# A change to a kernel

A Trainium2 kernel in raw Bass. Each change is traced through the code before it is run; then its result is given, and at the end why.

## The inputs

From the reference program:

~~~python
kernel_name = 'mk_decoder_postln_d1_seqx_r4_8301c0'
~~~

The reference program's inputs, by name, type and shape:

~~~text
x: float32 [2, 1024, 256]
ctx_1024: float32 [2, 77, 256]
mask_SxS2_bf1: bool [1024, 77]
L0_attn_w_qkv: float32 [256, 768]
L0_attn_w_proj: float32 [256, 256]
L0_xattn_Wq: float32 [256, 256]
L0_xattn_bq: float32 [256]
L0_xattn_Wk: float32 [256, 256]
L0_xattn_bk: float32 [256]
L0_xattn_Wv: float32 [256, 256]
L0_xattn_bv: float32 [256]
L0_xattn_Wo: float32 [256, 256]
L0_xattn_bo: float32 [256]
L0_ffn_w1_w: float32 [1024, 256]
L0_ffn_w1_s: float32 [1024]
L0_ffn_w2_w: float32 [1024, 256]
L0_ffn_w2_s: float32 [1024]
L0_ffn_h1_w: float32 [1024, 1024]
L0_ffn_h1_s: float32 [1024]
L0_ffn_h2_w: float32 [1024, 1024]
L0_ffn_h2_s: float32 [1024]
L0_ffn_w3_w: float32 [256, 1024]
L0_ffn_w3_s: float32 [256]
~~~

## The kernel

This version passes the check below. Parts that the changes do not touch are left out, as marked.

~~~python
from contextlib import ExitStack
import numpy as np
import concourse.bass as bass
from concourse import mybir
F32 = mybir.dt.float32
F32R = mybir.dt.float32r
BF16 = mybir.dt.bfloat16
U8 = mybir.dt.uint8
U16 = mybir.dt.uint16
I32 = mybir.dt.int32
ALU = mybir.AluOpType
ACT = mybir.ActivationFunctionType
AXX = mybir.AxisListType.X
P = 128
BATCH, T, D, H, HID, CTX = 2, 1024, 256, 16, 1024, 77
DH = D // H
NT = T // P
KD = D // P
KH = HID // P
NP = H // 2
# ... lines 21 to 25 left out
CP = CTX + 1
CHUNK = 512
NC = T // CHUNK
SCALE = DH ** -0.5
EPS = 1e-5
NEG = -3.0e38
V_LAG = 5
QKBUF = 5
# ... lines 34 to 39 left out
UNITS = [(hh, qt, half) for qt in range(NT) for half in range(1 + qt // 4) for hh in (1, 0)]
NU = len(UNITS)
STEPS = [(g, c, kb) for g in range(NG) for c in range(NC) for kb in range(4 * c + 4)]
LAST = len(STEPS)
NS = LAST // NG
CHUNKS = [(g, c) for g, c, kb in STEPS if kb == 0]
CHUNK_END = [1 + max(s for s in range(LAST) if STEPS[s][:2] == gc) for gc in CHUNKS]
def on_diagonal(s):
    return STEPS[s][2] >= 4 * STEPS[s][1]
def pair_base(p):
    return NS * (p // 2) - (7 if p % 2 == 0 else 1)
def stage_step(p):
    return pair_base(p) - 13
def turn_step(p, i):
    return pair_base(p) - 12 + i
def max_step(p, u):
    return pair_base(p) - 8 + u // 4
def rows_step(p):
    return pair_base(p) - 2
def y_step(n):
    return CHUNK_END[n] + 1
FIRST_STEP = stage_step(0)
FINAL_STEP = y_step(2 * NG - 1)
def check_step(n):
    return FIRST_STEP + 1 + n
NORM_STEP = y_step(2 * NG - 2) + 1
S_END = FINAL_STEP + 1
ROUNDS = []
for _s in range(FIRST_STEP, FINAL_STEP + 1):
    ROUNDS += [("turn", p, i) for p in range(NP) for i in range(4) if turn_step(p, i) == _s]
    ROUNDS += [("rows", p, 0) for p in range(NP) if rows_step(p) == _s]
    ROUNDS += [("y", n, 0) for n in range(2 * NG) if y_step(n) == _s]
    if _s == 0:
        EARLY = len(ROUNDS)
ROUND_AT = {r: n for n, r in enumerate(ROUNDS)}
XG = NG // 2
XN = NT * XG
XTURN, XVALUES, XY = 1, 2, 2 * XG
X_NORM = XY + 1
FFN_STEP = XN + 1
# ... lines 80 to 85 stand in the diff
    lags = {"yt": (0, 0), "proj": (1, 1), "xt": (3, 3), "q": (4, None)}
    return [(what, k, t) for what, lag in lags.items() for k, t in first if lag[k] is not None and first[k, t] + lag[k] == s]
PER = dict(
    x_t_in0=16, x_t_in1=16, ctx_in=64, x_in=16, rows_in0=64 * NG, rows_in1=64 * NG,
# ... lines 90 to 96 stand in the diff
    q_hi=NT, q_lo=NT, xunit_mm=XN, xmax_red=XN, xsub=XN, xturn_mm=XN, xexp_done=XN, xav_done=XN, xy_evac=NT, xy_mm=NT, xy_norm=2 * NT,
    o_mul=NT, o_add=NT, o_stats=NT, o_aggr=NT, o_eps=NT, o_rstd=NT, o_done=NT,
    f_mm=36 * NC, f_act=24 * NC, f_gate=KH * NC, f_hi=24 * NC, f_lo=24 * NC,
)
A_BANKS = (0, 1, 2)
S_BANKS = (3, 4, 5)
LATE_S_BANKS = (2, 3, 4, 5)
Y_BANK, R_BANK = 6, 7
QK_BANKS = ((2, 3), (0, 1))
V_BANKS = ((4, 5), (6, 7))
CTX_BANKS = ((0, 1), (6, 7))
FLAG_BANK = 5
FIRST_UNITS = (2 * NU, sum(max_step(p, u) < 0 for p in range(NP) for u in range(NU)))
SHARED = (6, 2)
assert LATE_SCORE % len(S_BANKS) == 0
XUNIT_PAIR, XTURN_PAIR = 1, 2
F_BANKS = (2, 3, 4, 5)
NORM_BANKS = {"yt": 0, "xt": 0, "proj": 1, "q": 1}
def norm_before(what, k, t):
    uses = [u for name, steps in (("S", S_END), ("X", X_END)) for s in range(steps) for which in (("yt", "proj"), ("xt", "q"))
            for u in norm_stages(name, s) if u[0] in which]
    uses = [u for u in uses[:uses.index((what, k, t))] if NORM_BANKS[u[0]] == NORM_BANKS[what]]
    return uses[-1] if uses else None
GROUPS = [(c, layer, m) for c in range(NC)
          for layer, m in [(w, m) for m in range(KH) for w in ("w1", "w2")] + [("h1", m) for m in range(KH)]
          + [("h2", m) for m in range(KH)] + [("w3", i) for i in range(4)]]
PER_CHUNK = len(GROUPS) // NC
ALONE = 56
SLOTS = [("X", 0, s) for s in range(FFN_STEP, X_END)] + [("Q", 1, t) for t in range(NT + V_LAG)] + \
        [("S", 1, s) for s in range(FIRST_STEP, S_END)] + [("X", 1, s) for s in range(X_END)] + [("F", 1, j) for j in range(ALONE)]
SLOT_AT = {slot: n for n, slot in enumerate(SLOTS)}
END_SLOT = len(SLOTS) + 4
PLAN = [
    (0, 0, ("w1", "w2"), ("X", 0, FFN_STEP), ("X", 0, X_END - 1)),
    (0, 0, ("h1",), ("Q", 1, 0), ("Q", 1, 5)),
    (0, 0, ("h2",), ("Q", 1, 6), ("Q", 1, 11)),
    (0, 0, ("w3",), ("Q", 1, 12), ("S", 1, -20)),
    (0, 1, ("w1", "w2"), ("S", 1, -19), ("S", 1, -16)),
    (0, 1, ("h1",), ("S", 1, -15), ("S", 1, -10)),
    (0, 1, ("h2",), ("S", 1, -9), ("S", 1, -4)),
# ... lines 137 to 146 left out
def products_in_order(groups):
    last = KH - 1
    work = []
    for n, (layer, m) in groups:
        if layer in ("w1", "w2"):
            work += [(n, i) for i in range(4)]
        elif m == 0:
            work += [(n + j, i) for j in range(2) for i in range(2 * last)]
            work += [(n + j, i) for j in range(2) for i in range(2 * last, 2 * KH)]
        elif m >= 2:
# ... lines 157 to 185 left out
def decoder_layer(nc, a):
    with ExitStack() as ctx:
        def sb(name, shape, dt):
            return ctx.enter_context(nc.sbuf_tensor(name, shape, dt))
# ... lines 190 to 199 left out
        ident = sb("ident", [P, P], F32)
        ident_bf = sb("ident_bf", [P, P], BF16)
        causal_bf = sb("causal_bf", [P, CHUNK], BF16)
        ones = sb("ones", [P, 1], F32)
        minus_half = sb("minus_half", [P, 1], F32)
        xmask_bias = sb("xmask_bias", [P, NT, CP], BF16)
        kx_blocks = [sb(f"kx_blocks_{n}", [P, KD, 4, CP], F32R) for n in ("hi", "lo")]
        xmax = sb("xmax", [P, 2, 2, 4], F32)
        vx = sb("vx", [P, VROW], F32)
        low_sums = sb("low_sums", [P, PIECES], F32)
        low_max = sb("low_max", [P, 1], F32)
        low_any = sb("low_any", [1, 1], I32)
        max_raw = sb("max_raw", [P, 2, 2, 2, NT], F32)
        max_split = sb("max_split", [P, 2, 2, 2, NT], F32R)
        max_rows = sb("max_rows", [32, 2, P], F32R)
        recip = sb("recip", [P, 16], F32)
        stats = [sb(n, [P, 2, 6], F32) for n in ("ln_stats", "o_stats")]
        mean_var = [sb(n, [P, 2, 2], F32) for n in ("ln_mean", "o_mean")]
        var_eps = [sb(n, [P, 2, 1], F32) for n in ("ln_var", "o_var")]
        rstd = [sb(n, [P, 2, 1], F32) for n in ("ln_rstd", "o_rstd")]
        tok0 = sb("tok0", [P, NT, D], F32)
        late = (nc.sbuf_base + 31) // 32 * 32
        tok = [tok0, nc.alloc_sbuf_tensor_at("tok1", [P, NT, D], F32, offset=late)]
        w_qkv = nc.alloc_sbuf_tensor_at("w_qkv", [P, KD, 3 * D], F32, offset=late)
        cos_t = nc.alloc_sbuf_tensor_at("cos_t", [P, NT, DH], F32, offset=late + 6144)
        sin_t = nc.alloc_sbuf_tensor_at("sin_t", [P, NT, DH], F32, offset=late + 6656)
        ARENA = 93184
        arena = [late + 8192, late + 8192 + ARENA]
        def at(q, name, shape, dt, offset):
            return nc.alloc_sbuf_tensor_at(f"{name}_s{q}", shape, dt, offset=arena[q] + offset)
        def both(name, shape, dt, offset):
            return [at(q, name, shape, dt, offset) for q in range(BATCH)]
        O_V, O_QK, O_STAGE, O_T = 0, 9216, 25600, 33792
        O_P = O_T + QKBUF * 8192
        O_Y = O_P + 16384
        v_sb = both("v_sb", [P, NT, VROW], F32, O_V)
        qk_tok = both("qk_tok", [P, 2, NP, NT, 2 * DH], F32, O_QK)
        x_tok = both("x_tok", [P, NT, D], F32, O_T + 3 * 8192)
        stage = [[at(q, f"stage_{n}", [P, NT * 2, 4, DH], F32R, O_STAGE + 4096 * i) for i, n in enumerate("qk")] for q in range(BATCH)]
        turned = [[[at(q, f"{n}_t{b}", [P, T], F32R, O_T + 8192 * b + 4096 * i) for i, n in enumerate("qk")]
# ... lines 240 to 245 stand in the diff
        w_kv = both("w_kv", [P, 2, KD, D], F32, O_P + 8192)
        ctx_t = both("ctx_t", [P, KD, CTX], F32, O_P + 12288)
        kx_f = both("kx_f", [P, KD, CTX], F32, O_P + 12928)
        kx_hl = [[at(q, f"kx_{n}", [P, KD, CTX], F32R, O_P + 13568 + 640 * i) for i, n in enumerate(("hi", "lo"))] for q in range(BATCH)]
        bias_v = both("bias_v", [P, D], F32, O_P + 14848)
        y_t = [[at(q, f"y_t{i}", [P, KD, P], F32, O_T + 4 * 8192 + 1024 * i) for i in range(2)] for q in range(BATCH)]
        x1_t = [[at(q, f"x1_t{i}", [P, KD, P], F32, O_T + 4 * 8192 + 2048 + 1024 * i) for i in range(2)] for q in range(BATCH)]
        resid = [[at(q, f"resid{i}", [P, D], F32, O_T + 4 * 8192 + 4096 + 1024 * i) for i in range(2)] for q in range(BATCH)]
        xq_f = both("xq_f", [P, KD, T], F32, O_QK + 8192)
        xq_hl = [[at(q, f"xq_{n}", [P, KD, T], F32R, O_STAGE + 8192 * i) for i, n in enumerate(("hi", "lo"))] for q in range(BATCH)]
        xdiff = [[at(q, f"xdiff{i}", [P, 2, 4, CP], F32, O_T + 8192 + 2560 * i) for i in range(3)] for q in range(BATCH)]
        xprob = [[at(q, f"xprob{i}", [P, 2, CHUNK], F32, O_P + 4096 * i) for i in range(4)] for q in range(BATCH)]
        x_hl = [[at(q, f"x_{n}", [P, KD, T], F32R, 8192 * i) for i, n in enumerate(("hi", "lo"))] for q in range(BATCH)]
        resid_f = [[at(q, f"resid_f{i}", [P, D], F32, O_Y + 1024 * i) for i in range(2)] for q in range(BATCH)]
        xmask_u8 = at(0, "xmask_u8", [P, NT, CTX], U8, O_T)
        checked = at(1, "checked", [P, PIECES, PW], F32, 0)
        low_halves = at(1, "low_halves", [P, PW], BF16, 4096 * PIECES)
        hid = [[[at(q, f"hid{b}_{n}", [P, KH, CHUNK], F32R, 25600 + 32768 * b + 16384 * i)
                 for i, n in enumerate(("hi", "lo"))] for b in range(2)] for q in range(BATCH)]
        act_raw = [[at(q, f"act_raw{i}", [P, CHUNK], F32, 16384 + 2048 * i) for i in range(3)] for q in range(BATCH)]
        silu_sb = both("silu_sb", [P, CHUNK], F32, 22528)
        ring_at = [O_T + 3 * 8192, O_T + 3 * 8192 + 4096, O_T + 2 * 8192, O_T + 2 * 8192 + 4096]
        ring = [at(1, f"ring{i}", [P, PW], F32, ring_at[i]) for i in range(RING)]
        ring_moved = {i: at(1, f"ring_moved{i}", [P, PW], F32, O_T + 4 * 8192 + 4096 * (i - 2)) for i in (2, 3)}
        home = [at(0, f"home{i}", [P, PW], F32, 4096 * i) for i in range(PIECES)]
        bank_pair = [ctx.enter_context(nc.psum_tensor(f"bank_pair{i}", [P, 2, CHUNK], F32)) for i in range(4)]
        bank = [bank_pair[i // 2][:, i % 2] for i in range(8)]
        def sem(name):
            return ctx.enter_context(nc.semaphore(name))
        w_in, mask_in, scratch_in = sem("w_in"), sem("mask_in"), sem("scratch_in")
        w_qkv_in, rope_in, check_in = [sem(n) for n in ("w_qk_in", "w_v_in")], sem("rope_in"), [sem(f"check_in{i}") for i in range(len(CHECK_PARTS))]
        ring_in = [sem(f"ring_in{i}") for i in range(RING)]
        home_in = sem("home_in")
        set_pool, set_dve = sem("set_pool"), sem("set_dve")
        out_done = sem("out_done")
        S = {n: sem(n) for n in PER}
        for n in "warm_mm check_act check_op flag_mm flag_set".split():
            S[n] = sem(n)
        L = dict(
            a=a, act_raw=act_raw, bank=bank, bank_pair=bank_pair, xprob=xprob, bias_v=bias_v, bias_o=bias_o, bk_t=bk_t, blocks=blocks, bq_t=bq_t, causal_bf=causal_bf,
# ... lines 286 to 292 stand in the diff
            w_kv=w_kv, w_o=w_o, w_proj=w_proj, w_q=w_q, w_qkv=w_qkv, w_qkv_in=w_qkv_in, x1_t=x1_t, x_hl=x_hl, x_t=x_t,
            x_tok=x_tok, xmask_bias=xmask_bias, xmask_u8=xmask_u8, y_sb=y_sb, y_t=y_t)
        with nc.Block() as block:
            build_layer(block, L, S)
def build_layer(block, L, S):
    a = L["a"]
    bank, ident, tok, turned, stage, prob = (L[k] for k in ("bank", "ident", "tok", "turned", "stage", "prob"))
    x_t, qk_tok, x_tok, v_sb, y_sb, vx = (L[k] for k in ("x_t", "qk_tok", "x_tok", "v_sb", "y_sb", "vx"))
    w_kv, ctx_t, kx_f, kx_hl, kx_blocks = (L[k] for k in ("w_kv", "ctx_t", "kx_f", "kx_hl", "kx_blocks"))
    xq_f, xq_hl, xdiff, xmax = (L[k] for k in ("xq_f", "xq_hl", "xdiff", "xmax"))
    max_raw, max_split, max_rows, recip = L["max_raw"], L["max_split"], L["max_rows"], L["recip"]
    y_t, x1_t, resid, resid_f = L["y_t"], L["x1_t"], L["resid"], L["resid_f"]
    x_hl, hid, act_raw, silu_sb, scales = (L[k] for k in ("x_hl", "hid", "act_raw", "silu_sb", "scales"))
    ring, ring_moved, home, ring_in, home_in = (L[k] for k in ("ring", "ring_moved", "home", "ring_in", "home_in"))
    stats, mean_var, var_eps, rstd = L["stats"], L["mean_var"], L["var_eps"], L["rstd"]
    low_halves, low_sums, low_max, low_any, checked = (L[k] for k in ("low_halves", "low_sums", "low_max", "low_any", "checked"))
    w_in, out_done, set_pool, set_dve = L["w_in"], L["out_done"], L["set_pool"], L["set_dve"]
    A_BANK, Y, R = [bank[i] for i in A_BANKS], bank[Y_BANK], bank[R_BANK]
    S_BANK = [bank[i] for i in S_BANKS]
    def wait(eng, q, name, n):
        eng.wait_ge(S[name], PER[name] * q + n)
    def first_sequence_done(eng):
        wait(eng, 0, "x_lo", NT)
    def round_bank(n):
        return Y if n < EARLY and n % 2 else R
    def qkt(q, p, which):
        return turned[q][p % QKBUF][which]
    def unit_bank(q, n):
        return bank[n % SHARED[q]] if n < FIRST_UNITS[q] else A_BANK[n % len(A_BANKS)]
    def units_ahead(q, n):
        if n < FIRST_UNITS[q]:
            return SHARED[q]
        return 2 if q and n < FIRST_UNITS[q] + 2 else len(A_BANKS)
    def score_bank(s, j):
        n = 4 * s + j
        if n >= LATE_SCORE:
            return bank[LATE_S_BANKS[(n - LATE_SCORE) % 4]]
        return S_BANK[n % len(S_BANKS)]
    x_units, x_turns = L["bank_pair"][XUNIT_PAIR], L["bank_pair"][XTURN_PAIR]
    xprob = L["xprob"]
# ... lines 333 to 336 left out
    def consumer(q, n):
# ... lines 338 to 340 left out
        return S[name], PER[name] * q + count * (2 if kind == "y" else 1)
# ... lines 342 to 352 left out
    def _(sp):
        def load_tokens(q, i):
            sl = slice(CHUNK * i, CHUNK * (i + 1))
# ... lines 356 to 363 left out
        def move_rows(q, p):
            wait(sp, q, "rows_evac", p + 1)
            wait(sp, q, "turn_evac", 4 * p + 4)
            wait(sp, q, "max_mm", NU * (p + 1))
# ... lines 368 to 372 left out
        def attention(q, s):
            for p in range(NP):
                if rows_step(p) != s:
                    continue
                if p == 6:
                    wait(sp, q, "score_mm", 4 * NS * 2)
# ... lines 379 to 390 left out
        def store(q, t):
            wait(sp, q, "o_done", t + 1)
            sp.dma_start(a["out"][q].rearrange("(t p) n -> p t n", p=P)[:, t, :], tok[q][:, t, :]).then_inc(out_done, 16)
# ... lines 394 to 435 left out
        sp.wait_ge(out_done, 16 * NT * BATCH)
    @block.tensor
    def _(pe):
# ... lines 439 to 447 left out
        def project_v(q, t):
# ... lines 449 to 452 left out
            elif V_BANKS[q] == CTX_BANKS[q]:
# ... lines 454 to 474 left out
        def turn(q, p, i):
            if i == 0:
                wait(pe, q, "stage_hi", 2 * (p + 1))
                wait(pe, q, "stage_lo", 2 * (p + 1))
            out = use_round(q, ("turn", p, i))
            st = stage[q][i % 2][:].bitcast(F32)
            for j in range(4):
                t = 4 * (i // 2) + j
                m = pe.transpose(out[:, P * j:P * (j + 1)], st[:, 2 * t:2 * t + 2].rearrange("p h a e -> p (h a e)"), ident[:])
            m.then_inc(S["round_mm"], 1)
        def max_unit(q, p, u):
            n = NU * p + u
            if u == 0:
                wait(pe, q, "turn_evac", 4 * p + 2)
            if UNITS[u][1] == 4 and UNITS[u - 1][1] == 3:
                wait(pe, q, "turn_evac", 4 * (p + 1))
            ahead = units_ahead(q, n)
            if n >= ahead:
                wait(pe, q, "max_red", n - ahead + 1)
            hh, qt, half = UNITS[u]
            k0, k1 = CHUNK * half, min(CHUNK * (half + 1), P * (qt + 1))
            out, r = unit_bank(q, n), slice(SLOT * hh, SLOT * (hh + 1))
            mm(out[:, 0:k1 - k0], qkt(q, p, 0)[r, P * qt:P * (qt + 1)], qkt(q, p, 1)[r, k0:k1], start=True, stop=True).then_inc(S["max_mm"], 1)
        def rows(q, p):
            wait(pe, q, "max_op", 3 * (p + 1))
            out = use_round(q, ("rows", p, 0))
            src = max_split[:, p % 2].rearrange("p h r t -> p (h r t)").bitcast(F32)
            pe.transpose(out[0:32, 0:P], src, ident[:]).then_inc(S["round_mm"], 1)
        def y_turn(q, n):
            wait(pe, q, "y_evac", n + 1)
            use_round(q, ("y", n, 0))
            for i in range(4):
                m = pe.transpose(R[:, P * i:P * (i + 1)], y_sb[q][:, P * i:P * (i + 1)], ident[:])
            m.then_inc(S["round_mm"], 1)
        def score(q, s, j):
            g, c, kb = STEPS[s]
            if s % NS == 0 and j == 0:
                wait(pe, q, "rows_in0", 64 * (g + 1))
                wait(pe, q, "rows_in1", 64 * (g + 1))
            q0 = max(0, kb - 4 * c) * P
# ... lines 515 to 521 stand in the diff
            elif j == 0 and q == 0:
                wait(pe, q, "max_red", 2 * NU)
            elif j == 0:
                wait(pe, 0, "o_mul", NT)
            p, r = 2 * g + j // 2, slice(SLOT * (j % 2), SLOT * (j % 2 + 1))
            mm(score_bank(s, j)[:, 0:CHUNK - q0], qkt(q, p, 1)[r, P * kb:P * (kb + 1)],
# ... lines 528 to 534 stand in the diff
            n = CHUNKS.index((g, c))
            if s == 0:
                pe.wait_ge(*consumer(q, EARLY - 1))
                pe.wait_ge(*consumer(q, EARLY - 2))
            if kb == 0 and n:
                wait(pe, q, "y_evac", n)
            q0 = diag * P
            for j in range(4):
                m = mm(Y[32 * j:32 * (j + 1), q0:CHUNK], v_window(v_sb[q][:, kb], 4 * g + j),
                       prob[q][4 * (s % 2) + j][:, 0:CHUNK - q0], start=kb == 0, stop=kb == 4 * c + 3)
            m.then_inc(S["av_done"], 1)
        def norm_bank_free(q, what, k, t):
            before = norm_before(what, k, t)
            if before:
                what, k, t = before
                wait(pe, q, {"yt": "yt_evac", "proj": "ln_add", "xt": "xt_evac", "q": "q_add"}[what], NT * k + t + 1)
                if k and what == "xt":
                    wait(pe, q, "x_lo", t + 1)
        def y_to_features(q, k, t):
            n = NT * k + t
            if k:
                wait(pe, q, "xy_norm", 2 * (t + 1))
            elif t in (0, NT // 2):
                wait(pe, q, "y_norm", 16 if t else 14)
            if n == 0:
                wait(pe, q, "max_red", NU * NP)
            norm_bank_free(q, "yt", k, t)
            for i in range(KD):
                m = pe.transpose(norm_bank("yt")[:, P * i:P * (i + 1)], tok[q][:, t, P * i:P * (i + 1)], ident[:])
            m.then_inc(S["yt_mm"], 1)
        def project_out(q, k, t):
            n = NT * k + t
            wait(pe, q, "yt_evac", n + 1)
            norm_bank_free(q, "proj", k, t)
            for i in range(KD):
                m = mm(norm_bank("proj"), y_t[q][t % 2][:, i], L["w_o" if k else "w_proj"][:, i], start=i == 0, stop=i == KD - 1)
            m.then_inc(S["proj_mm"], 1)
        def x_to_features(q, k, t):
            n = NT * k + t
            wait(pe, q, "ln_done", n + 1)
            norm_bank_free(q, "xt", k, t)
            for i in range(KD):
                m = pe.transpose(norm_bank("xt")[:, P * i:P * (i + 1)], tok[q][:, t, P * i:P * (i + 1)], ident[:])
            m.then_inc(S["xt_mm"], 1)
        def project_q(q, t):
            wait(pe, q, "xt_evac", t + 1)
            norm_bank_free(q, "q", 0, t)
            for half in range(KD):
                for i in range(KD):
                    m = mm(norm_bank("q")[:, P * half:P * (half + 1)], L["w_q"][:, i, P * half:P * (half + 1)], x1_t[q][t % 2][:, i],
                           start=i == 0, stop=i == KD - 1)
            m.then_inc(S["q_mm"], 1)
        def norm_products(q, stage_name, s, which):
            for what, k, t in norm_stages(stage_name, s):
                if what == "yt" and what in which:
                    y_to_features(q, k, t)
                if what == "proj" and what in which:
                    project_out(q, k, t)
                if what == "xt" and what in which:
                    x_to_features(q, k, t)
                if what == "q" and what in which:
                    project_q(q, t)
        def x_unit(q, n):
# ... lines 598 to 604 stand in the diff
            if first == 0:
                wait(pe, q, "q_hi", t + 1)
                wait(pe, q, "q_lo", t + 1)
            mask = L["xmask_bias"][:, t].unsqueeze(1).to_broadcast([P, 4, CP])
            for i in range(2):
                mm(x_units[:, i, 0:4 * CP].rearrange("p (j k) -> p j k", k=CP), L["ident_bf"][:], mask, start=True, stop=False)
            for part, (of_q, of_k) in enumerate(((0, 0), (0, 1), (1, 0))):
                for i in range(2):
                    half, r = (first + i) // 2, slice(SLOT * i, SLOT * (i + 1))
                    m = mm(x_units[:, i, 0:4 * CP], xq_hl[q][of_q][r, half, P * t:P * (t + 1)],
                           kx_blocks[of_k][r, half].rearrange("p j k -> p (j k)"), start=False, stop=part == 2)
            m.then_inc(S["xunit_mm"], 1)
        def x_turn(q, n):
            wait(pe, q, "xsub", n + 1)
            if n:
                wait(pe, q, "xexp_done", n)
            for i in range(2):
                for j in range(4):
                    m = pe.transpose(x_turns[0:CTX, i, P * j:P * (j + 1)], xdiff[q][n % 3][:, i, j, 0:CTX], ident[:])
            m.then_inc(S["xturn_mm"], 1)
        def x_values(q, n):
            t, first = n // XG, 2 * (n % XG)
            wait(pe, q, "xexp_done", n + 1)
            if n == 0:
                wait(pe, q, "y_evac", 2 * NG)
            elif first == 0:
                wait(pe, q, "xy_evac", t)
            for i in range(2):
                for j in range(4):
                    m = mm(Y[32 * j:32 * (j + 1), P * (first + i):P * (first + i + 1)], v_window(vx[0:CTX], 4 * (first + i) + j),
                           xprob[q][n % 4][0:CTX, i, P * j:P * (j + 1)], start=True, stop=True)
            m.then_inc(S["xav_done"], 1)
        def x_y_turn(q, t):
            wait(pe, q, "xy_evac", t + 1)
            if t:
                wait(pe, q, "xy_norm", 2 * t)
            else:
                wait(pe, q, "y_norm", 4 * NG)
            for g in range(NG):
                m = pe.transpose(R[:, P * g:P * (g + 1)], y_sb[q][:, P * g:P * (g + 1)], ident[:])
            m.then_inc(S["xy_mm"], 1)
        def f_bank_free(q, n):
# ... lines 647 to 653 left out
            elif layer == "w2":
                wait(pe, q, "f_gate", KH * c + m + 1)
            elif layer == "w3":
# ... lines 657 to 663 left out
        def f_product(q, n, i, exact):
# ... lines 665 to 678 left out
            if layer in ("w1", "w2"):
# ... lines 680 to 682 left out
                o = mm(out[:], view(tile_w12(f_weights(q, n, 0)[:], m, int(layer == "w2"), k), True),
                       view(x_hl[q][part][:, k, CHUNK * c:CHUNK * (c + 1)]), start=i == 0, stop=i == last)
# ... lines 685 to 711 left out
        def attention(q, s, slot=None, exact=True):
# ... lines 713 to 716 left out
            units = [(p, u) for p in range(NP) for u in range(NU) if max_step(p, u) == s]
            for j in range(4):
                if 0 <= s < LAST:
# ... lines 720 to 728 left out
                        y_turn(q, i)
                if j % 2:
                    f_products(slot, exact, j // 2, 2)
            norm_products(q, "S", s, ("yt", "proj"))
            if 0 <= s - 1 < LAST:
                values(q, s - 1)
            norm_products(q, "S", s, ("xt", "q"))
        def cross_attention(q, s, slot=None, exact=True):
            if s < XN:
                x_unit(q, s)
            norm_products(q, "X", s, ("yt", "proj"))
            if 0 <= s - XVALUES < XN:
                x_values(q, s - XVALUES)
            if 0 <= s - XTURN < XN:
                x_turn(q, s - XTURN)
            if s >= XY and (s - XY) % XG == 0 and (s - XY) // XG < NT:
                x_y_turn(q, (s - XY) // XG)
            f_products(slot, exact)
            norm_products(q, "X", s, ("xt", "q"))
        def from_the_branch(exact):
            for k, (stage_name, q, s) in enumerate(SLOTS):
                if stage_name == "Q":
                    if s == 0:
                        first_sequence_done(pe)
                    projections(q, s, k, exact)
                if stage_name == "S":
                    attention(q, s, k, exact)
                if stage_name == "X":
                    cross_attention(q, s, k, exact)
                if stage_name == "F":
                    f_products(k, exact)
        pe.wait_ge(set_pool, 11)
        for i in range(WARM):
            m = pe.transpose(R[:, P * (i % 4):P * (i % 4 + 1)], ident[:], ident[:])
        m.then_inc(S["warm_mm"], 1)
        pe.wait_ge(L["w_qkv_in"][0], 16)
        for t in range(NT + V_LAG):
            projections(0, t)
        pe.wait_ge(set_dve, 4)
        pe.wait_ge(w_in, 16 * 9)
# ... lines 769 to 775 stand in the diff
                pe.wait_ge(S["flag_set"], 1)
            cross_attention(0, s)
        with pe.register("low_bits_any") as found:
            pe.reg_load(found, low_any[0:1, 0:1])
            with pe.If_eq(found, 0):
                from_the_branch(exact=True)
            with pe.If_ne(found, 0):
                from_the_branch(exact=False)
    @block.scalar
    def _(act):
        def evac_round(q, key, out, name, rows=P, columns=CHUNK):
            wait(act, q, "round_mm", ROUND_AT[key] + 1)
            src = round_bank(ROUND_AT[key])[0:rows, 0:columns]
            act.activation(out, src, ACT.Copy).then_inc(S[name], 1)
        def check_piece(n):
            for part, (i, j) in enumerate(CHECK_PARTS):
                if n == i:
                    act.wait_ge(L["check_in"][part], 16)
            if n:
                act.wait_ge(S["check_act"], n)
            act.activation(low_halves[:], checked[:, n].bitcast(U16)[:, ::2], ACT.Copy, accum_out=low_sums[:, n:n + 1]).then_inc(S["check_act"], 1)
        def v_evac(q, t):
            wait(act, q, "v_mm", t + 1)
            if t == 0:
                wait(act, q, "filled", 3)
            act.activation(v_sb[q][:, t, 0:H * VW].rearrange("p (h w) -> p h w", w=VW)[:, :, 0:DH],
                           bank[V_BANKS[q][t % 2]][:, 0:D].rearrange("p (h e) -> p h e", e=DH), ACT.Copy).then_inc(S["v_evac"], 1)
        def turn_evac(q, p, i):
            if p >= QKBUF:
                wait(act, q, "score_mm", 4 * NS * ((p - QKBUF) // 2 + 1))
            c = CHUNK * (i // 2)
            evac_round(q, ("turn", p, i), qkt(q, p, i % 2)[:, c:c + CHUNK], "turn_evac")
        def rows_evac(q, p):
            if p >= 2:
                wait(act, q, f"rows_in{p % 2}", 64 * (p // 2))
            evac_round(q, ("rows", p, 0), max_rows[:, p % 2], "rows_evac", 32, P)
        def exps(q, s, heads):
            g, c, kb = STEPS[s]
# ... lines 814 to 819 stand in the diff
        def y_evac(q, n):
            if n:
                wait(act, q, "round_mm", ROUND_AT[("y", n - 1, 0)] + 1)
            wait(act, q, "av_done", CHUNK_END[n])
            act.activation(y_sb[q][:], Y[:], ACT.Copy).then_inc(S["y_evac"], 1)
        def yt_evac(q, k, t):
            n = NT * k + t
            wait(act, q, "yt_mm", n + 1)
            if n >= 2:
                wait(act, q, "proj_mm", n - 1)
            else:
                wait(act, q, "score_mm", 4 * NS * (NG - 1))
            act.activation(y_t[q][t % 2][:], norm_bank("yt").rearrange("p (k n) -> p k n", k=KD), ACT.Copy).then_inc(S["yt_evac"], 1)
        def xt_evac(q, k, t):
            wait(act, q, "xt_mm", NT * k + t + 1)
            if k == 0 and t >= 2:
                wait(act, q, "q_mm", t - 1)
            out = x_hl[q][0][:, :, P * t:P * (t + 1)] if k else x1_t[q][t % 2][:]
            act.activation(out, norm_bank("xt").rearrange("p (k n) -> p k n", k=KD), ACT.Copy).then_inc(S["xt_evac"], 1)
        def q_hi(q, t):
            wait(act, q, "q_add", t + 1)
            act.activation(xq_hl[q][0][:, :, P * t:P * (t + 1)], xq_f[q][:, :, P * t:P * (t + 1)], ACT.Copy).then_inc(S["q_hi"], 1)
        def norm_evacs(q, s):
            for what, k, t in norm_stages("S", s):
                if what == "yt":
                    yt_evac(q, k, t)
                if what == "xt":
                    xt_evac(q, k, t)
                if what == "q":
                    q_hi(q, t)
        def x_exp(q, n):
            wait(act, q, "xturn_mm", n + 1)
            if n >= 4:
                wait(act, q, "xav_done", n - 3)
            else:
                wait(act, q, "av_done", LAST)
            act.activation(xprob[q][n % 4][0:CTX], x_turns[0:CTX], ACT.Exp, scale=SCALE).then_inc(S["xexp_done"], 1)
        def x_y_evac(q, t):
            wait(act, q, "xav_done", XG * (t + 1))
            if t:
# ... lines 860 to 863 left out
        def f_work(slot):
            for q, n in F_AFTER[slot]:
                c, layer, m = GROUPS[n]
                if layer == "w1":
# ... lines 868 to 870 left out
                    act.activation(silu_sb[q][:], f_bank(n)[:], ACT.Silu, scale=scales[:, 0, m:m + 1]).then_inc(S["f_act"], 1)
                if layer in ("h1", "h2"):
# ... lines 873 to 876 left out
                    act.activation(act_raw[q][r % 3][:], f_bank(n)[:], ACT.Gelu, scale=scales[:, 1 + LAYER_NUMBER[layer], m:m + 1]).then_inc(S["f_act"], 1)
# ... lines 878 to 880 left out
        def attention(q, s):
            if s == FIRST_STEP:
                wait(act, q, "rope_add", NT)
            if 0 <= s < LAST:
# ... lines 885 to 890 left out
            if 0 <= s < LAST:
# ... lines 892 to 930 left out
    def _(dve):
# ... lines 932 to 957 left out
        def stage_hi(q, p):
# ... lines 959 to 963 left out
            for i in range(2):
                src = qk_tok[q][:, i, p].rearrange("p t (h e) -> p (t h) e", h=2).unsqueeze(2).to_broadcast([P, 2 * NT, 2, DH])
                dst = stage[q][i][:, :, 0:3 if i else 2:2 if i else 1]
                dve.tensor_copy(dst, src).then_inc(S["stage_hi"], 1)
            for i in range(2) if p == 0 else ():
                wait(dve, q, "stage_hi", i + 1)
                src = qk_tok[q][:, i, p].rearrange("p t (h e) -> p (t h) e", h=2)
                tt(stage[q][i][:, :, 1 if i else 2], src, stage[q][i][:, :, 0].bitcast(F32), ALU.subtract).then_inc(S["stage_lo"], 1)
        def reduce_unit(q, p, u):
            n = NU * p + u
            hh, qt, half = UNITS[u]
            if u == 0 and p >= 2:
                wait(dve, q, "max_op", 3 * (p - 1))
            wait(dve, q, "max_mm", n + 1)
            left = P * (qt + 1) - CHUNK * half
            out = unit_bank(q, n)
            dst = max_raw[:, p % 2, hh, half, qt:qt + 1]
            if left > CHUNK:
                dve.tensor_reduce(dst, out[:], AXX, ALU.max).then_inc(S["max_red"], 1)
            else:
                dve.tensor_tensor_reduce(out=out[:, 0:left], in0=out[:, 0:left], in1=L["causal_bf"][:, CHUNK - left:CHUNK],
                                         scale=1.0, scalar=NEG, op0=ALU.add, op1=ALU.max, accum_out=dst).then_inc(S["max_red"], 1)
        def join_max(q, p):
            raw_max = max_raw[:, p % 2]
            wait(dve, q, "max_red", NU * (p + 1))
            tt(raw_max[:, :, 0, 4:NT], raw_max[:, :, 0, 4:NT], raw_max[:, :, 1, 4:NT], ALU.max).then_inc(S["max_op"], 1)
# ... lines 990 to 994 left out
        def y_norm(q, n):
# ... lines 996 to 998 left out
            rc = recip[:].rearrange("p (i j o) -> p i j o", i=4, j=4)
# ... lines 1000 to 1005 left out
        def x_y_norm(q, t):
            wait(dve, q, "xy_mm", t + 1)
            y = R[:].rearrange("p (h e) -> p h e", h=H)
            rc = recip[:].unsqueeze(2)
# ... lines 1010 to 1040 left out
        def q_add(q, t):
            wait(dve, q, "q_mm", t + 1)
            tt(xq_f[q][:, :, P * t:P * (t + 1)], norm_bank("q").rearrange("p (a n) -> p a n", a=KD),
               L["bq_t"][:].unsqueeze(2).to_broadcast([P, KD, P]), ALU.add).then_inc(S["q_add"], 1)
        def x_softmax(q, n):
            src = x_units[:, :, 0:4 * CP].rearrange("p i (j k) -> p i j k", k=CP)[:, :, :, 0:CTX]
            wait(dve, q, "xunit_mm", n + 1)
            dve.tensor_reduce(xmax[:, n % 2], src, AXX, ALU.max).then_inc(S["xmax_red"], 1)
# ... lines 1049 to 1051 left out
            tt(xdiff[q][n % 3][:, :, :, 0:CTX], src, xmax[:, n % 2].unsqueeze(3).to_broadcast([P, 2, 4, CTX]), ALU.subtract).then_inc(S["xsub"], 1)
# ... lines 1053 to 1122 left out
        def attention(q, s):
            for p in range(NP):
                if stage_step(p) == s:
                    stage_hi(q, p)
            for p in range(NP):
                for u in range(NU):
                    if max_step(p, u) == s:
                        reduce_unit(q, p, u)
                if max_step(p, NU - 1) == s:
# ... lines 1132 to 1137 left out
            if q == 0 and s == LAST:
# ... lines 1139 to 1161 left out
        dve.memset(L["xmask_bias"][:], 0.0).then_inc(set_dve, 1)
        dve.wait_ge(L["rope_in"], 16 * 2)
        dve.wait_ge(set_pool, 11)
        for t in range(NT):
            projections(0, t)
            if t == 3:
                mask_bias()
        for s in range(FIRST_STEP, S_END):
            attention(0, s)
        dve.wait_ge(S["flag_mm"], 1)
        dve.tensor_copy(low_any[:], bank[FLAG_BANK][0:1, 0:1]).then_inc(S["flag_set"], 1)
        for s in range(FFN_STEP):
            cross_attention(0, s)
        for k in range(END_SLOT):
            f_work(k)
            stage_name, q, s = SLOTS[k] if k < len(SLOTS) else ("F", 1, 0)
            if stage_name == "Q":
                projections(q, s)
            if stage_name == "S":
                attention(q, s)
            if stage_name == "X":
                cross_attention(q, s)
    @block.gpsimd
    def _(pool):
        pt = pool.tensor_tensor
        def fill(q):
            pool.memset(v_sb[q][:], 1.0).then_inc(S["filled"], 1)
            pool.memset(stage[q][0][:, :, 3].bitcast(F32), 0.0).then_inc(S["filled"], 1)
            pool.memset(stage[q][1][:, :, 3].bitcast(F32), -1.0).then_inc(S["filled"], 1)
        def rope_add(q, t):
            wait(pool, q, "rope_mul", 3 * (t + 1))
            out = qk_tok[q][:, :, :, t].rearrange("p a b e -> p (a b) e")
            ra, rb = (r[q][t % 2][:].rearrange("p (a e) -> p a e", a=2 * NP) for r in (L["rope_a"], L["rope_b"]))
            pt(out, ra, rb, ALU.add).then_inc(S["rope_add"], 1)
        def stage_lo(q, p):
            for i in range(2):
                wait(pool, q, "stage_hi", 2 * p + i + 1)
                src = qk_tok[q][:, i, p].rearrange("p t (h e) -> p (t h) e", h=2)
                pt(stage[q][i][:, :, 1 if i else 2], src, stage[q][i][:, :, 0].bitcast(F32), ALU.subtract).then_inc(S["stage_lo"], 1)
        def select(q, s):
# ... lines 1202 to 1208 stand in the diff
        def split_max(q, p):
            raw_max, sp = max_raw[:, p % 2], max_split[:, p % 2]
            wait(pool, q, "max_op", 3 * p + 1)
            if p >= 2:
                wait(pool, q, "round_mm", ROUND_AT[("rows", p - 2, 0)] + 1)
            pool.tensor_copy(sp[:, :, 0], raw_max[:, :, 0]).then_inc(S["max_op"], 1)
            wait(pool, q, "max_op", 3 * p + 2)
            pt(sp[:, :, 1], raw_max[:, :, 0], sp[:, :, 0].bitcast(F32), ALU.subtract).then_inc(S["max_op"], 1)
        def ln_rstd(n):
            pool.wait_ge(S["ln_aggr"], n + 1)
            if n >= 2:
                pool.wait_ge(S["ln_done"], n - 1)
            pool.tensor_scalar(var_eps[0][:, n % 2], mean_var[0][:, n % 2, 1:2], EPS, None, ALU.add).then_inc(S["ln_eps"], 1)
            pool.wait_ge(S["ln_eps"], n + 1)
            pt(rstd[0][:, n % 2], var_eps[0][:, n % 2], L["minus_half"][:], ALU.pow).then_inc(S["ln_rstd"], 1)
        def out_rstd(n):
            pool.wait_ge(S["o_aggr"], n + 1)
            if n >= 2:
                pool.wait_ge(S["o_done"], n - 1)
            pool.tensor_scalar(var_eps[1][:, n % 2], mean_var[1][:, n % 2, 1:2], EPS, None, ALU.add).then_inc(S["o_eps"], 1)
            pool.wait_ge(S["o_eps"], n + 1)
            pt(rstd[1][:, n % 2], var_eps[1][:, n % 2], L["minus_half"][:], ALU.pow).then_inc(S["o_rstd"], 1)
        def f_work(slot):
            for q, n in F_AFTER[slot]:
                c, layer, m = GROUPS[n]
                if layer == "w3":
                    out_rstd(NT * q + 4 * c + m)
                elif layer != "w1":
                    r = 24 * c + 8 * LAYER_NUMBER[layer] + m
                    dst = hid[q][int(layer == "h1")]
                    wait(pool, q, "f_hi", r + 1)
                    pt(dst[1][:, m], act_raw[q][r % 3][:], dst[0][:, m].bitcast(F32), ALU.subtract).then_inc(S["f_lo"], 1)
        def context_blocks(q):
            wait(pool, q, "ctx_split", 2)
            pool.wait_ge(w_in, 16 * 9)
            for part in range(2):
                for half in range(KD):
                    pt(kx_blocks[part][:, half, :, 0:CTX], kx_hl[q][part][:, half].bitcast(F32).unsqueeze(1).to_broadcast([P, 4, CTX]),
                       L["blocks"][:].unsqueeze(2).to_broadcast([P, 4, CTX]), ALU.mult).then_inc(S["ctx_blocks"], 1)
        def projections(q, t):
# ... lines 1249 to 1252 left out
        def attention(q, s):
            for p in range(1, NP):
                if stage_step(p) == s:
                    stage_lo(q, p)
            if 0 <= s < LAST:
                select(q, s)
            for p in range(NP):
                if max_step(p, NU - 1) == s:
                    split_max(q, p)
            norm_work(q, "S", s)
        def norm_work(q, stage_name, s):
            for what, k, t in norm_stages(stage_name, s):
                if what == "q":
                    wait(pool, q, "q_hi", t + 1)
                    sl = slice(P * t, P * (t + 1))
                    pt(xq_hl[q][1][:, :, sl], xq_f[q][:, :, sl], xq_hl[q][0][:, :, sl].bitcast(F32), ALU.subtract).then_inc(S["q_lo"], 1)
# ... lines 1269 to 1279 left out
        pool.memset(L["ones"][:], 1.0).then_inc(set_pool, 1)
        pool.memset(L["minus_half"][:], -0.5).then_inc(set_pool, 1)
# ... lines 1282 to 1288 left out
        last = L["causal_bf"][:, CHUNK - P:CHUNK]
# ... lines 1290 to 1322 left out
def kernel(**inputs):
# ... lines 1324 to 1346 left out
    aps["out"] = nc.dram_tensor("out_0", (BATCH, T, D), F32, kind="ExternalOutput").ap()
# ... lines 1348 to 1350 left out
~~~

## The check

Each version is built for the chip and then run in the instruction-level simulator with its race detector on. The run must end, and the outputs must be finite and agree with the reference within bounds. A version can fail by a data race, a semaphore race, a deadlock, NaN or inf, wrong values, a read of memory that it has not written, or a refusal by the build. The simulator fills memory that was never written with NaN and refuses most reads of bytes that still belong to an earlier tile.

## Change 1, to the kernel above

~~~diff
--- before.py
+++ after.py
@@ -80,6 +80,9 @@
 X_END = XG * (NT - 1) + X_NORM + 4
 LATE_SCORE = 4 * (1 + max(max_step(p, u) for p in range(NP) for u in range(NU)))
 BY_VECTOR = [4 * end > LATE_SCORE for end in CHUNK_END]
+def exps_done(s, j):
+    n = 4 * s + j + 1
+    return n if n <= LATE_SCORE else LATE_SCORE + (n - LATE_SCORE + 1) // 2
 def norm_stages(stage, s):
     first = {(0, t): NORM_STEP + t for t in range(NT // 2)} if stage == "S" else \
             {(0, t): t - NT // 2 for t in range(NT // 2, NT)} | {(1, t): XG * t + X_NORM for t in range(NT)}
@@ -90,7 +93,7 @@
     filled=3, qk_mm=NT, v_mm=NT, rope_mul=3 * NT, rope_add=NT, v_evac=NT,
     ctx_mm=2, ctx_add=2, ctx_split=2, ctx_blocks=4,
     stage_hi=2 * NP, stage_lo=2 * NP, round_mm=len(ROUNDS), turn_evac=4 * NP, rows_evac=NP, y_norm=4 * NG,
-    max_mm=NU * NP, max_red=NU * NP, max_op=3 * NP, score_mm=4 * LAST, exp_done=4 * LAST,
+    max_mm=NU * NP, max_red=NU * NP, max_op=3 * NP, score_mm=4 * LAST, exp_done=exps_done(LAST - 1, 3),
     select_done=4 * sum(on_diagonal(s) for s in range(LAST)), av_done=LAST, y_evac=2 * NG,
     yt_mm=2 * NT, yt_evac=2 * NT, proj_mm=2 * NT, ln_add=2 * NT, ln_stats=2 * NT, ln_aggr=2 * NT, ln_eps=2 * NT,
     ln_rstd=2 * NT, ln_done=2 * NT, xt_mm=2 * NT, xt_evac=2 * NT, q_mm=NT, q_add=NT, bo_add=NT, x_lo=NT,
@@ -240,6 +243,7 @@
                    for b in range(QKBUF)] for q in range(BATCH)]
         x_t = both("x_t", [P, KD, T], F32, O_T + 8192 * (QKBUF - 1))
         prob = [[at(q, f"prob{i}", [P, CHUNK], F32, O_P + 2048 * i) for i in range(8)] for q in range(BATCH)]
+        prob_pair = [[at(q, f"prob_pair{i}", [P, 2, CHUNK], F32, O_P + 4096 * i) for i in range(4)] for q in range(BATCH)]
         y_sb = both("y_sb", [P, CHUNK], F32, O_Y)
         rope_a = [[at(q, f"rope_a{i}", [P, CHUNK], F32, O_P + 2048 * i) for i in range(2)] for q in range(BATCH)]
         rope_b = [[at(q, f"rope_b{i}", [P, CHUNK], F32, O_P + 4096 + 2048 * i) for i in range(2)] for q in range(BATCH)]
@@ -286,7 +290,7 @@
             check_in=check_in, checked=checked, cos_t=cos_t, ctx_t=ctx_t, hid=hid, home=home,
             home_in=home_in, ident=ident, ident_bf=ident_bf, kx_blocks=kx_blocks, kx_f=kx_f, kx_hl=kx_hl, no_key=no_key, low_any=low_any, low_halves=low_halves, low_sums=low_sums,
             low_max=low_max, mask_in=mask_in, max_raw=max_raw, max_rows=max_rows, max_split=max_split, mean_var=mean_var,
-            minus_half=minus_half, ones=ones, out_done=out_done, prob=prob, qk_tok=qk_tok, xdiff=xdiff, xmax=xmax, xq_f=xq_f, xq_hl=xq_hl, recip=recip,
+            minus_half=minus_half, ones=ones, out_done=out_done, prob=prob, prob_pair=prob_pair, qk_tok=qk_tok, xdiff=xdiff, xmax=xmax, xq_f=xq_f, xq_hl=xq_hl, recip=recip,
             resid=resid, resid_f=resid_f, ring=ring, ring_moved=ring_moved, ring_in=ring_in, rope_a=rope_a, rope_b=rope_b, rope_in=rope_in, rstd=rstd,
             scale_w3=scale_w3, scales=scales, scratch_in=scratch_in, set_dve=set_dve, set_pool=set_pool, silu_sb=silu_sb,
             sin_t=sin_t, stage=stage, stats=stats, tok=tok, turned=turned, v_sb=v_sb, var_eps=var_eps, vx=vx, w_in=w_in,
@@ -515,7 +519,9 @@
             n = 4 * s + j
             if n == LATE_SCORE:
                 wait(pe, q, "max_red", NU * NP)
-            if n > LATE_SCORE:
+            if n >= LATE_SCORE + 4:
+                wait(pe, q, "exp_done", exps_done(s - 1, j))
+            elif n > LATE_SCORE:
                 wait(pe, q, "exp_done", n - len(LATE_S_BANKS) + 1)
             elif n >= len(S_BANKS):
                 wait(pe, q, "exp_done", n - len(S_BANKS) + 1)
@@ -528,7 +534,7 @@
                qkt(q, p, 0)[r, CHUNK * c + q0:CHUNK * (c + 1)], start=True, stop=True).then_inc(S["score_mm"], 1)
         def values(q, s):
             g, c, kb = STEPS[s]
-            wait(pe, q, "exp_done", 4 * s + 4)
+            wait(pe, q, "exp_done", exps_done(s, 3))
             diag = max(0, kb - 4 * c) if kb >= 4 * c else 0
             if on_diagonal(s):
                 wait(pe, q, "select_done", 4 * sum(on_diagonal(i) for i in range(s + 1)))
@@ -598,7 +604,7 @@
             t, first = n // XG, 2 * (n % XG)
             if n == 0:
                 wait(pe, q, "ctx_blocks", 4)
-                wait(pe, q, "exp_done", 4 * LAST)
+                wait(pe, q, "exp_done", PER["exp_done"])
                 wait(pe, q, "max_red", NU * NP)
             else:
                 wait(pe, q, "xsub", n)
@@ -769,7 +775,7 @@
         for s in range(FIRST_STEP, S_END):
             attention(0, s)
         pe.wait_ge(S["check_op"], 2)
-        wait(pe, 0, "exp_done", 4 * LAST)
+        wait(pe, 0, "exp_done", PER["exp_done"])
         mm(bank[FLAG_BANK][0:1, 0:1], low_max[:], L["ones"][:], start=True, stop=True).then_inc(S["flag_mm"], 1)
         for s in range(FFN_STEP):
             if s == XTURN:
@@ -814,6 +820,12 @@
             n = CHUNK - max(0, kb - 4 * c) * P
             if s >= 2 and heads[0] == 0:
                 wait(act, q, "av_done", s - 1)
+            if 4 * s >= LATE_SCORE:
+                j = heads[0]
+                wait(act, q, "score_mm", 4 * s + heads[1] + 1)
+                act.activation(L["prob_pair"][q][2 * (s % 2) + j // 2][:, :, 0:n], L["bank_pair"][LATE_S_BANKS[j] // 2][:, :, 0:n],
+                               ACT.Exp, scale=SCALE).then_inc(S["exp_done"], 1)
+                return
             for j in heads:
                 wait(act, q, "score_mm", 4 * s + j + 1)
                 act.activation(prob[q][4 * (s % 2) + j][:, 0:n], score_bank(s, j)[:, 0:n], ACT.Exp, scale=SCALE).then_inc(S["exp_done"], 1)
@@ -1202,7 +1214,7 @@
             if not on_diagonal(s):
                 return
             for j in range(4):
-                wait(pool, q, "exp_done", 4 * s + j + 1)
+                wait(pool, q, "exp_done", exps_done(s, j))
                 pr = prob[q][4 * (s % 2) + j][:, 0:P]
                 pool.affine_select(out=pr, in_=pr, compare_op=ALU.is_ge, fill=0.0, base=0,
                                    pattern=[[1, P]], channel_multiplier=-1).then_inc(S["select_done"], 1)
~~~

### Trace

1. The hunks, in order.
 - `exps_done(s, j)` is new and maps a score to an `exp_done` count.
 - `PER["exp_done"]` becomes `exps_done(LAST - 1, 3)`.
 - `prob_pair` is a new [P, 2, CHUNK] F32 alias at `O_P + 4096 * i`, and it goes into `L`.
 - `score`: a new wait for `n >= LATE_SCORE + 4`.
 - `values`: the wait becomes `exps_done(s, 3)`.
 - `x_unit` and the flag matmul wait on `PER["exp_done"]`.
 - `exps`: for late steps, one ScalarE Exp covers a pair of banks and increments once.
 - `select`: the wait becomes `exps_done(s, j)`.

2. Constants. The printed `x_turn` and `XG = NG // 2` fit NG = 4, with four heads per group (`4 * g + j`, H = 16). The definition of NG is in left-out lines. NS = 4 + 8 = 12 and LAST = 48. `UNITS` has (4 + 8) * 2 = 24 entries, so NU = 24. `pair_base(7)` = 36 - 1 = 35, and `max_step(7, 23)` = 35 - 8 + 5 = 32. LATE_SCORE is therefore 4 * 33 = 132, and 132 % 3 = 0 satisfies the assert. Late steps are s = 33..47.

3. Does `exps_done` count what ScalarE increments? For s <= 32 it gives 4s + j + 1, one per head. For s = 33, n - 132 is 1, 2, 3, 4, which gives 133, 133, 134, 134. For s = 40, n - 132 is 29..32, which gives 147, 147, 148, 148; seven late steps precede it, with 14 increments, so its two are the 147th and 148th. For s = 47, j = 3 gives 132 + 61 // 2 = 162. The increments total 132 + 15 * 2 = 162 = PER. The second sequence starts at base 162, the value the first one ends on. All of this rests on `exps` being called with (0, 1) and (2, 3). The call lines are left out, but `heads[0] == 0` in the old code shows that a step is split into several head groups.

4. Do the source banks match? `score_bank` for late n gives `LATE_S_BANKS[(n - 132) % 4]`, and since 132 is a multiple of 4 the index is j: banks 2, 3, 4, 5. The new read uses `bank_pair[LATE_S_BANKS[j] // 2]`. For j = 0 that is pair 1, banks 2 and 3; for j = 2 it is pair 2, banks 4 and 5. `bank[i]` is `bank_pair[i // 2][:, i % 2]`, so the halves land in head order.

5. Do the destinations match? At s = 33, j = 0 the index is 2, at byte O_P + 8192. `prob[4]` is at O_P + 2048 * 4 = O_P + 8192, and the second half at +2048 is `prob[5]`. At j = 2, index 3 gives O_P + 12288 = `prob[6]`. At s = 34, indices 0 and 1 give `prob[0..3]`. The highest byte is O_P + 16384, the same end as `prob[7]`, so no space is added. `values` and `select` read these bytes as `prob`; both names describe the same F32 rows.

6. Are all bytes read written first? `score` writes columns 0 to CHUNK - q0, with q0 = max(0, kb - 4c) * P. The Exp reads 0 to n, the same number. At kb = 4c + 3 this is 128 columns in each half. The untouched tail of either bank is skipped by the `[:, :, 0:n]` slice.

7. Is the new operand legal? The input is PSUM, [P, 2, n], spanning two banks, and at n = 512 it holds 1024 elements. ScalarE reads PSUM in any dtype, and its stated PSUM free limit of 4K is not passed. The printed `x_exp` uses the same form over `x_turns[0:CTX]`, another two-bank [., 2, 512] read. The output is F32 in SBUF.

8. Can ScalarE read a bank while TensorE writes it? The Trainium skill's PSUM page makes any two-engine access of one bank and quadrant at once a collision. The pair Exp waits for `score_mm` >= 4s + heads[1] + 1, and matmuls complete in program order, so both scores of the pair are finished. Next comes the overwrite.
 - n = 132 (bank 2): `max_red` at NU * NP, then `exp_done` 130. The last bank 2 users were max units.
 - n = 133 (bank 3): waits 130, which is exp of 129, on bank 129 % 3 = 0, bank 3.
 - n = 134 waits 131 (exp of 130, bank 4), and n = 135 waits 132 (exp of 131, bank 5).
 - n = 136 and 137 wait `exps_done(33, 0 or 1)` = 133, the pair over banks 2 and 3.
 - n = 138 and 139 wait 134.
 - n = 191 (s = 47, j = 3) waits `exps_done(46, 3)` = 160, the second pair of s = 46.
 Every reuse follows the reader's own increment.

9. Can the prob buffers be overwritten early? `heads[0] == 0` still waits `av_done` s - 1, placed above the new branch. At s = 33 that is 32, so values(31), the last reader of `prob[4..7]`, is done. ScalarE is a strict FIFO, so the (2, 3) pair starts behind that wait. Select's writes to these buffers at s - 2 were awaited by that `values`.

10. Does waiting for both scores close a cycle? The old code already ran exp(s, 0) and then blocked the queue on score(s, 1). What changes is that exp(s, 0)'s completion now needs score(s, 1). Between those scores TensorE could run hidden-position round work: rows(7) at step 33, y turns at 37 and 41. `rows` needs `max_op` 24, from `split_max` at pool step 32, ahead of select(33). The y turn at 37 needs `y_evac` of the chunk ending at 36, fed by values(35) during step 36. None needs an exp of the same step. Of the Exps, a late score(s, j) needs only those of s - 1, whose four scores are already issued, and values(s - 1) follows the four scores of s. No cycle appears.

11. Select on diagonal late steps: at s = 36 (g = 3, c = 0, kb = 0), j = 0 waits 132 + 7 = 139. Three late steps give 6 increments, so 139 is the pair containing head 0, and j = 2 waits 140. `values` waits 140 and the `select_done` count, which is unchanged.

12. Stale constants: the two printed `4 * LAST` = 192 waits on `exp_done` are both replaced by 162. The remaining printed plain-count waits are in `score` for n < 136; they ask for at most 132, where one count is one head. X units overwrite banks 2 and 3 after 162, and `x_turn` on banks 4 and 5 follows on the same queue. Left-out waits on this semaphore cannot be checked. Only ScalarE increments `exp_done` in the printed code, in queue order, so no second source can meet a wait.

13. Weighing. No printed line yields a fault. The riskiest new access is the two-bank Exp beside the next step's scores; `wait(pe, q, "exp_done", exps_done(s - 1, j))` and the wait for `heads[1] + 1` close it. The residual risk is the hidden call of `exps` and any hidden `exp_done` count. The forecast is that the version passes.

Verdict before the run: it passes the check (chance of passing: 90 in 100).

### Result

The version read memory that it had not written, or went out of bounds.

~~~text
RuntimeError: Attempt to read data for sbuf tensor prob4_s0_89 (id: 82) accessed memory that's potentially conflicting with
  - prob_pair2_s0_103 (line 232, 
~~~

## Trying a fix

The message says that a read of `prob4_s0` touched bytes conflicting with `prob_pair2_s0`; it is cut after "(line 232," and names no instruction. At s = 33 the new branch computes index 2 * (33 % 2) = 2 and writes `prob_pair[0][2]` at O_P + 8192, where `prob[0][4]` lies. Step 33 is g = 2, c = 1, kb = 5, so it is diagonal: `select` likely reads `prob[0][4]` first, and `values(0, 33)` would read it too. The pair tensor still owns the bytes. Equal addresses and dtypes, on which trace step 5 relied, do not join two allocations. The added `prob_pair` allocation sets this off. A repair must give writer and readers one tensor. Making `prob` halves of `prob_pair` mends every printed use and both sequences at once, as `bank` already does over `bank_pair`.

~~~diff
--- before.py
+++ after.py
@@ -243,6 +243,6 @@
                    for b in range(QKBUF)] for q in range(BATCH)]
         x_t = both("x_t", [P, KD, T], F32, O_T + 8192 * (QKBUF - 1))
-        prob = [[at(q, f"prob{i}", [P, CHUNK], F32, O_P + 2048 * i) for i in range(8)] for q in range(BATCH)]
         prob_pair = [[at(q, f"prob_pair{i}", [P, 2, CHUNK], F32, O_P + 4096 * i) for i in range(4)] for q in range(BATCH)]
+        prob = [[prob_pair[q][i // 2][:, i % 2] for i in range(8)] for q in range(BATCH)]
         y_sb = both("y_sb", [P, CHUNK], F32, O_Y)
         rope_a = [[at(q, f"rope_a{i}", [P, CHUNK], F32, O_P + 2048 * i) for i in range(2)] for q in range(BATCH)]
~~~

Every printed probability write and read now goes through four pair tensors, so no second name owns the bytes. `prob[q][i]` keeps address O_P + 2048 * i and shape [P, CHUNK], and its printed uses slice it as `bank` views are sliced. The space total and all semaphore counts stay. The risks are a left-out use that needs a tensor handle, ownership taken over a whole pair tensor, and a later count fault that this stop hid; the trace's counts make the last unlikely. Chance of passing: 90 in 100.

The patched version passed the check.

The run confirms that views of the pair tensors end the refusal; it was not made on a chip. The patch only quiets the check: addresses, instructions and waits are unchanged, and it gives up nothing. "The added `prob_pair` allocation sets this off" is false, since the late Exp's write through it does. "Every printed probability write and read" leaves out `xprob`, and "four pair tensors" holds for each sequence. No other printed place needs mending.

## Why change 1 failed

The check refuses most reads of bytes that still belong to another tensor, and the message with the two printed offsets shows that an equal address does not lift this. Before the change each Exp of `exps` wrote through `prob`, the name its readers use. By the code, `select` waits for `exps_done(s, j)` before it reads the same F32 bytes, so only the checker objects to this pair. A chip run of either version: not run.

The trace in hindsight. The forecast was wrong at step 5. It wrote "both names describe the same F32 rows", taking equal addresses as enough, and never asked under which name the bytes were last written.

Step 13's "No printed line yields a fault" repeats the miss of step 5. `bank` offered the contrast: it is sliced from `bank_pair`, so step 4's two names are one tensor, while step 5's were two until the patched version made them one.

Step 11 opened the late diagonal steps at s = 36. Steps 33 to 35 are diagonal as well (kb = 5, 6, 7), and s = 33 is the first step at which bytes written by a pair Exp are read as `prob`. The counts of 133 to 162 and the bank reuse in steps 3 and 8 recount correctly.

To carry over. When a change writes through a new tensor allocated over existing bytes, check under which name each later reader takes them. For this simulator views of one tensor may write and read the same bytes. A second allocation over them is allowed too, as `xprob` over `prob` shows, but most reads through one tensor of bytes last written through the other are refused, even at the same address.
